# A change to a kernel

A Trainium2 kernel in raw Bass. Each change is traced through the code before it is run; then its result is given, and at the end why.

## The inputs

From the reference program:

~~~python
kernel_name = 'mk_xattn_ffn_d1_seqx_r8_f685d3'
~~~

The reference program's inputs, by name, type and shape:

~~~text
x: float32 [4, 256, 256]
ctx_512: float32 [4, 256, 64]
L0_xattn_Wq: float32 [64, 64]
L0_xattn_Wk: float32 [64, 64]
L0_xattn_gamma_raw: float32 []
L0_ffn_gate_w: float32 [8, 256]
L0_ffn_w1: float32 [8, 128, 256]
L0_ffn_w2: float32 [8, 256, 128]
L0_ffn_w3: float32 [8, 128, 256]
L0_ffn_ws1: float32 [128, 256]
L0_ffn_ws2: float32 [256, 128]
L0_ffn_ws3: float32 [128, 256]
~~~

## The kernel

This version passes the check below. Parts that the changes do not touch are left out, as marked.

~~~python
import concourse.bass as bass
from concourse import mybir
from contextlib import ExitStack
F32 = mybir.dt.float32
F32R = mybir.dt.float32r
ALU = mybir.AluOpType
ACT = mybir.ActivationFunctionType
P = 128
B = 4
N = 256
D = 256
DC = 64
HEADS = 4
T = N // P
KD = D // P
E = 8
INTER = 128
TOPK = int(N * 0.3)
SIM_SCALE = 1.0 / (float(DC // HEADS) ** 0.5 * HEADS)
LOWEST = -3.0e38
ROUNDS = (TOPK + 7) // 8
KTH = (TOPK - 1) % 8
WINDOW = 24
AIM = TOPK - WINDOW // 2 - 1
FIRST_PIVOT = 0.6
DENSITY = 118.0
FILL = 6
SLOTS = 1 + E // 2
def experts_of(slot):
    return [0] if slot == 0 else [2 * slot - 1, 2 * slot]
def attention_ffn(nc, x, ctxT, wqkT, gamma, gateT, w1t, w3t, w2t, ws1t, ws3t, ws2t, out):
    es = ExitStack()
    with es:
        def sb(name, shape, dt=F32):
            return es.enter_context(nc.sbuf_tensor(name, shape, dt))
        def pb(name):
            return es.enter_context(nc.psum_tensor(name, [P, 512], F32))
        def sem(name):
            return es.enter_context(nc.semaphore(name))
        x_sb = sb("x_sb", [P, B, T, D])
# ... lines 41 to 54 left out
        minus_half = sb("minus_half", [P, T])
        plus_half = sb("plus_half", [P, T])
        ones = sb("ones", [P, 1])
        above = sb("above", [P, T, WINDOW])
        euler = sb("euler", [P, T, E])
# ... lines 60 to 73 left out
        over = sb("over", [P, T, N])
        near = sb("near", [P, T, WINDOW])
        place = sb("place", [P, T, WINDOW])
        hit = sb("hit", [P, 1])
        hits = sb("hits", [1, 1], mybir.dt.int32)
        kth_pick = sb("kth_pick", [P, T, WINDOW])
        kth = sb("kth", [P, T])
        sig = [sb(f"sig{i}", [P, T, N]) for i in range(2)]
        masked = sb("masked", [P, T, N])
        st1 = sb("st1", [P, T, 6])
        mv1 = sb("mv1", [P, T, 2])
        var1 = sb("var1", [P, T])
        rs1 = sb("rs1", [P, T])
        c1 = sb("c1", [P, T])
        sc1 = sb("sc1", [P, T])
        mc1 = sb("mc1", [P, T])
        bi1 = sb("bi1", [P, T])
        ln1 = sb("ln1", [P, T, N])
        base = sb("base", [P, T, N])
        x1 = [sb(f"x1_{i}", [P, T, D]) for i in range(2)]
        st2 = sb("st2", [P, T, 6])
        mv2 = sb("mv2", [P, T, 2])
        var2 = sb("var2", [P, T])
        rs2 = sb("rs2", [P, T])
        z = sb("z", [P, T, D])
        z_hi = [sb(f"z_hi{i}", [P, KD, N], F32R) for i in range(2)]
        z_lo = [sb(f"z_lo{i}", [P, KD, N], F32R) for i in range(2)]
        lgx = sb("lgx", [P, T, E + FILL])
        lgT = sb("lgT", [2 * E, N])
        lgp = sb("lgp", [P, T, 2, E])
        lg8 = sb("lg8", [P, T, 8])
        take = sb("take", [P, T, 8])
        rest = sb("rest", [P, T, E + FILL])
        lgd = sb("lgd", [P, T, E])
# ... lines 108 to 120 left out
        fin = [sb(f"fin{b}", [P, T, D]) for b in range(B)]
        ps_a = pb("ps_a")
        ps_b = pb("ps_b")
        ps_h = [pb("ps_h0"), pb("ps_h1")]
        ps_u = [pb("ps_u0"), pb("ps_u1")]
        ps_c = pb("ps_c")
# ... lines 127 to 129 left out
        x_in = [sem(f"x_in{b}") for b in range(B)]
# ... lines 131 to 135 left out
        dve_self = sem("dve_self")
# ... lines 137 to 152 left out
        sim_ready = sem("sim_ready")
        sim_copied = sem("sim_copied")
        tanh_ready = sem("tanh_ready")
        sig_ready = sem("sig_ready")
        stats0_ready = sem("stats0_ready")
        step_ready = sem("step_ready")
        pivot_ready = sem("pivot_ready")
        hit_ready = sem("hit_ready")
        hits_ready = sem("hits_ready")
        fallback = [sem(f"fallback{b}") for b in range(B)]
        lgT_ready = sem("lgT_ready")
        lgT_copied = sem("lgT_copied")
        stats1_ready = sem("stats1_ready")
        norm1_done = sem("norm1_done")
        base_ready = sem("base_ready")
        masked_ready = sem("masked_ready")
        maskT_ready = sem("maskT_ready")
        x1_ready = sem("x1_ready")
        stats2_ready = sem("stats2_ready")
        rs2_ready = sem("rs2_ready")
        z_ready = sem("z_ready")
        zT_ready = sem("zT_ready")
        zhi_ready = sem("zhi_ready")
        zlo_ready = sem("zlo_ready")
        logits_ready = sem("logits_ready")
        lgd_ready = sem("lgd_ready")
        exp_ready = sem("exp_ready")
        comb_ready = sem("comb_ready")
        combT_ready = sem("combT_ready")
# ... lines 182 to 186 left out
        spread_ready = sem("spread_ready")
        gc_ready = sem("gc_ready")
        ghi_ready = sem("ghi_ready")
        glo_ready = sem("glo_ready")
        glo_last = sem("glo_last")
        down_done = sem("down_done")
        fin_ready = sem("fin_ready")
        out_done = sem("out_done")
        block = es.enter_context(nc.Block())
        @block.sync
        def _(sp):
            sp.dma_start(wqk_sb[:, :, :], wqkT).then_inc(ctx0_in, 16)
            sp.dma_start(ctx_sb[:, 0:N], ctxT[:, 0:N]).then_inc(ctx0_in, 16)
            sp.dma_start(x_sb[:, 0, :, :], x[0].rearrange("(t p) d -> p t d", p=P)).then_inc(x_in[0], 16)
            sp.dma_start(up_raw[:, 0, 0, :, :], ws1t).then_inc(w_in[0], 16)
            sp.dma_start(up_raw[:, 0, 1, :, :], ws3t).then_inc(w_in[0], 16)
            sp.dma_start(dn_raw[:, 0, :], ws2t).then_inc(w_in[0], 16)
            for s in range(1, SLOTS):
                e = 2 * s - 2
                sp.dma_start(up_raw[:, 1 + e:3 + e, 0, :, :], w1t[:, e:e + 2, :, :]).then_inc(w_in[s], 16)
                sp.dma_start(up_raw[:, 1 + e:3 + e, 1, :, :], w3t[:, e:e + 2, :, :]).then_inc(w_in[s], 16)
                sp.dma_start(dn_raw[:, 1 + e:3 + e, :], w2t[:, e:e + 2, :]).then_inc(w_in[s], 16)
                if s == 1:
                    sp.dma_start(ctx_sb[:, N:], ctxT[:, N:]).then_inc(ctx_in, 16)
            for b in range(1, B):
                sp.dma_start(x_sb[:, b, :, :], x[b].rearrange("(t p) d -> p t d", p=P)).then_inc(x_in[b], 16)
            for b in range(B):
                sp.wait_ge(fin_ready, b + 1)
                sp.dma_start(out[b].rearrange("(t p) d -> p t d", p=P), fin[b][:, :, :]).then_inc(out_done, 16)
            sp.wait_ge(out_done, 16 * B)
        @block.gpsimd
        def _(pool):
            done = [0]
            def link(ins):
                done[0] += 1
                ins.then_inc(pool_self, 1)
                pool.wait_ge(pool_self, done[0])
            def lower_up(s):
                a, z_ = 2 * s - 1, 2 * s + 1
                pool.wait_ge(w_hi, 2 * s + 1)
                nc.gpsimd.tensor_tensor(up_lo[:, a:z_], up_raw[:, a:z_], up_hi[:, a:z_].bitcast(F32),
                                        ALU.subtract).then_inc(up_lo_ready, 1)
            def lower_down(s):
                a, z_ = 2 * s - 1, 2 * s + 1
                pool.wait_ge(w_hi, 2 * s + 2)
                nc.gpsimd.tensor_tensor(dn_lo[:, a:z_], dn_raw[:, a:z_], dn_hi[:, a:z_].bitcast(F32),
                                        ALU.subtract).then_inc(dn_lo_ready, 1)
            def norm1(b):
                pool.wait_ge(stats1_ready, b + 1)
                link(nc.gpsimd.tensor_scalar(var1[:, :], mv1[:, :, 1], 1e-5, None, ALU.add))
                link(nc.gpsimd.tensor_tensor(rs1[:, :], var1[:, :], minus_half[:, :], ALU.pow))
                if b == 0:
                    pool.wait_ge(gamma_ready, 1)
                link(nc.gpsimd.tensor_scalar(c1[:, :], rs1[:, :], g_rest[:, 0:1], None, ALU.mult))
                nc.gpsimd.tensor_scalar(sc1[:, :], c1[:, :], 1.0, None, ALU.add)
                link(nc.gpsimd.tensor_tensor(mc1[:, :], mv1[:, :, 0], c1[:, :], ALU.mult))
                link(nc.gpsimd.tensor_scalar(bi1[:, :], mc1[:, :], -1.0, None, ALU.mult))
                for t in range(T):
                    last = nc.gpsimd.tensor_scalar(ln1[:, t, :], x_sb[:, b, t, :], sc1[:, t:t + 1],
                                                   bi1[:, t:t + 1], ALU.mult, ALU.add)
                last.then_inc(norm1_done, 1)
            def deviation(b):
                pool.wait_ge(stats0_ready, b + 1)
                link(nc.gpsimd.tensor_tensor(dev[:, :], mv0[:, :, 1], plus_half[:, :], ALU.pow))
                nc.gpsimd.tensor_scalar(step[:, :], dev[:, :], 1.0 / DENSITY, None, ALU.mult).then_inc(step_ready, 1)
            def sigmoid(b):
                pool.wait_ge(tanh_ready, b + 1)
                nc.gpsimd.tensor_scalar(sig[b % 2][:, :, :], sig[b % 2][:, :, :], g_quarter[:, 0:1], g_quarter[:, 0:1],
                                        ALU.mult, ALU.add).then_inc(sig_ready, 1)
            def add_masked(b):
                pool.wait_ge(norm1_done, b + 1)
                pool.wait_ge(masked_ready, T * (b + 1))
                nc.gpsimd.tensor_tensor(base[:, :, :], ln1[:, :, :], masked[:, :, :],
                                        ALU.add).then_inc(base_ready, 1)
            def norm2(b):
                pool.wait_ge(stats2_ready, b + 1)
                link(nc.gpsimd.tensor_scalar(var2[:, :], mv2[:, :, 1], 1e-5, None, ALU.add))
                nc.gpsimd.tensor_tensor(rs2[:, :], var2[:, :], minus_half[:, :], ALU.pow).then_inc(rs2_ready, 1)
            def exps(b):
                pool.wait_ge(lgd_ready, b + 1)
                nc.gpsimd.tensor_tensor(ex[:, :, :], euler[:, :, :], lgd[:, :, :], ALU.pow).then_inc(exp_ready, 1)
            def low_g(b, s):
                i = SLOTS * b + s
                w = N * len(experts_of(s))
                pool.wait_ge(ghi_ready, i + 1)
                nc.gpsimd.tensor_tensor(g_lo[i % 3][:, :w], gc[i % 2][:, :w], g_hi[i % 3][:, :w].bitcast(F32),
                                        ALU.subtract).then_inc(glo_ready, 1)
            nc.gpsimd.memset(plus_half[:, :], 0.5)
            nc.gpsimd.memset(minus_half[:, :], -0.5)
            nc.gpsimd.memset(ident[:, :], 0.0).then_inc(ident_ready, 1)
            pool.wait_ge(ident_ready, 1)
            nc.gpsimd.affine_select(out=ident[:, :], in_=ident[:, :], compare_op=ALU.not_equal, fill=1.0, base=0,
                                    pattern=[[-1, P]], channel_multiplier=1).then_inc(ident_ready, 1)
            nc.gpsimd.memset(ones[:, :], 1.0)
            nc.gpsimd.iota(above[:, :, :], pattern=[[0, T], [-1, WINDOW]], base=TOPK - 1, channel_multiplier=0,
                           allow_small_or_imprecise_dtypes=True).then_inc(above_ready, 1)
            nc.gpsimd.memset(euler[:, :, :], 2.718281828459045)
            nc.gpsimd.memset(lgx[:, :, :], LOWEST)
            nc.gpsimd.memset(take[:, :, :], LOWEST).then_inc(consts_ready, 1)
            link(nc.gpsimd.memset(pick[:, :, :], 0.0))
            for half in range(2):
                last = nc.gpsimd.affine_select(out=pick[:, :, :], in_=pick[:, :, :], compare_op=ALU.not_equal,
                                               fill=1.0, base=-E * half, pattern=[[-1, E], [0, P]],
                                               channel_multiplier=1)
# ... lines 291 to 304 left out
            for b in range(B):
# ... lines 306 to 328 left out
                if b + 2 < B:
                    norm1(b + 2)
        @block.scalar
        def _(act):
            nc.scalar.preload_act_table(ACT.Silu)
            act.dma_start(gamma_sb[:, :], gamma.partition_broadcast(P)).then_inc(gamma_in, 16)
            act.dma_start(gate_sb[:, :, :], gateT).then_inc(gate_in, 16)
            def upper_parts(s):
                ps = experts_of(s)
                a, z_ = ps[0], ps[-1] + 1
                act.wait_ge(w_in[s], 48)
                nc.scalar.activation(up_hi[:, a:z_], up_raw[:, a:z_], ACT.Copy).then_inc(w_hi, 1)
                nc.scalar.activation(dn_hi[:, a:z_], dn_raw[:, a:z_], ACT.Copy).then_inc(w_hi, 1)
            def copy_qk(b):
                act.wait_ge(qk_ready, b + 1)
                for a in range(2):
                    nc.scalar.activation(qkT[:, a, :], ps_b[a * DC:(a + 1) * DC, 0:N], ACT.Copy)\
                        .then_inc(qk_copied, 1)
            def copy_scores(b):
                v = ps_b[:, :].rearrange("p (t n) -> p t n", t=T)
                if b >= 2:
                    act.wait_ge(masked_ready, T * (b - 1))
                for t in range(T):
                    act.wait_ge(sim_ready, b + 1)
                    nc.scalar.activation(scores[b % 2][:, t, :], v[:, t, :], ACT.Copy).then_inc(sim_copied, 1)
                nc.scalar.activation(sig[b % 2][:, :, :], v, ACT.Tanh, scale=SIM_SCALE / 2).then_inc(tanh_ready, 1)
            def high_z(b):
                act.wait_ge(zT_ready, b + 1)
                if b >= 2:
                    act.wait_ge(u_ready, SLOTS * (b - 1))
                nc.scalar.activation(z_hi[b % 2][:, :, :], ps_b[:, :].rearrange("p (k n) -> p k n", k=KD),
                                     ACT.Copy).then_inc(zhi_ready, 1)
            def copy_logits(b):
                act.wait_ge(lgT_ready, b + 1)
                nc.scalar.activation(lgT[:, :], ps_a[0:2 * E, 0:N], ACT.Copy).then_inc(lgT_copied, 1)
            def copy_combT(b):
                act.wait_ge(combT_ready, b + 1)
                if b >= 1:
                    act.wait_ge(spread_ready, 4 * b)
                nc.scalar.activation(combT[:, :], ps_a[0:2 * E, 0:N], ACT.Copy).then_inc(combT_copied, 1)
            def silu(b, s):
                i = SLOTS * b + s
                w = N * len(experts_of(s))
                act.wait_ge(h_ready, i + 1)
                if i >= 2:
                    act.wait_ge(prod_ready, i - 1)
                nc.scalar.activation(sil[i % 2][:, :w], ps_h[i % 2][:, :w], ACT.Silu).then_inc(silu_ready, 1)
            def high_g(b, s):
                i = SLOTS * b + s
                w = N * len(experts_of(s))
                if s == 0:
                    act.wait_ge(prod_ready, i + 1)
                else:
                    act.wait_ge(gc_ready, 4 * b + s)
                if i >= 3:
                    act.wait_ge(down_done, i - 2)
                nc.scalar.activation(g_hi[i % 3][:, :w], gc[i % 2][:, :w], ACT.Copy).then_inc(ghi_ready, 1)
            copy_qk(0)
            copy_scores(0)
            act.wait_ge(gamma_in, 16)
            nc.scalar.activation(g_tanh[:, :], gamma_sb[:, :], ACT.Tanh, scale=0.5).then_inc(gamma_tanh, 1)
            upper_parts(0)
            copy_qk(1)
            upper_parts(1)
            copy_scores(1)
            act.wait_ge(gate_in, 16)
            nc.scalar.activation(gate_r[:, :, 0, :], gate_sb[:, :, :], ACT.Copy).then_inc(gate_hi, 1)
            upper_parts(2)
            act.wait_ge(pick_ready, 1)
            nc.scalar.activation(pick_r[:, :, :], pick[:, :, :], ACT.Copy).then_inc(pick_rounded, 1)
            upper_parts(3)
            upper_parts(4)
            high_z(0)
            for b in range(B):
                silu(b, 0)
                copy_logits(b)
                if b + 2 < B:
                    copy_qk(b + 2)
                high_g(b, 0)
                silu(b, 1)
                if b + 2 < B:
                    copy_scores(b + 2)
                silu(b, 2)
                silu(b, 3)
                copy_combT(b)
                high_g(b, 1)
                silu(b, 4)
                high_g(b, 2)
                high_g(b, 3)
                if b + 1 < B:
                    high_z(b + 1)
                high_g(b, 4)
        @block.vector
        def _(dve):
            done = [0]
            near_mark = [0] * T
            def link(ins):
                done[0] += 1
                ins.then_inc(dve_self, 1)
                dve.wait_ge(dve_self, done[0])
            def stats(src, st, mv, ready):
                for t in range(T):
                    last = nc.vector.bn_stats(st[:, t, :], src[:, t, :])
                link(last)
                for t in range(T):
                    last = nc.vector.bn_aggr(mv[:, t, :], st[:, t, :])
                last.then_inc(ready, 1)
            def norm1(b):
                dve.wait_ge(x_in[b], 16)
                if b >= 1:
                    dve.wait_ge(norm1_done, b)
                stats(x_sb[:, b], st1, mv1, stats1_ready)
            def above_pivot(b, n):
                for t in range(T):
                    last = nc.vector.tensor_scalar(over[:, t, :], scores[b % 2][:, t, :], pivot[n][:, t:t + 1], 0.0,
                                                   ALU.is_gt, ALU.add, accum_out=count[:, t:t + 1])
                return last
            def score_stats(b):
                for t in range(T):
                    dve.wait_ge(sim_copied, T * b + t + 1)
                    last = nc.vector.bn_stats(st0[:, t, :], scores[b % 2][:, t, :])
                link(last)
                for t in range(T):
                    last = nc.vector.bn_aggr(mv0[:, t, :], st0[:, t, :])
                last.then_inc(stats0_ready, 1)
            def first_pivot(b):
                dve.wait_ge(stats0_ready, b + 1)
                dve.wait_ge(step_ready, b + 1)
                link(nc.vector.scalar_tensor_tensor(pivot[0][:, :], dev[:, :], FIRST_PIVOT, mv0[:, :, 0],
                                                    ALU.mult, ALU.add))
                link(above_pivot(b, 0))
            def second_pivot(b):
                link(nc.vector.scalar_tensor_tensor(delta[:, :], count[:, :], float(AIM), step[:, :],
                                                    ALU.subtract, ALU.mult))
                link(nc.vector.tensor_tensor(pivot[1][:, :], pivot[0][:, :], delta[:, :], ALU.add))
                link(above_pivot(b, 1))
            def drop_above(b):
                link(nc.vector.scalar_tensor_tensor(left[:, :, :], over[:, :, :], LOWEST, scores[b % 2][:, :, :],
                                                    ALU.mult, ALU.add))
            def take_near(b, r):
                for t in range(T):
                    if r > 0:
                        dve.wait_ge(dve_self, near_mark[t])
                        nc.vector.match_replace(out=left[:, t, :], in_to_replace=near[:, t, 8 * r - 8:8 * r],
                                                in_values=left[:, t, :], imm_value=LOWEST).then_inc(dve_self, 1)
                        done[0] += 1
                        near_mark[t] = done[0]
                for t in range(T):
                    if r > 0:
                        dve.wait_ge(dve_self, near_mark[t])
                    nc.vector.max(near[:, t, 8 * r:8 * r + 8], left[:, t, :]).then_inc(dve_self, 1)
                    done[0] += 1
                    near_mark[t] = done[0]
            def pick_kth(b):
                dve.wait_ge(dve_self, near_mark[T - 1])
                dve.wait_ge(above_ready, 1)
                link(nc.vector.tensor_tensor(place[:, :, :], above[:, :, :],
                                             count[:, :].unsqueeze(2).broadcast_to([P, T, WINDOW]), ALU.is_equal))
                if b >= 1:
                    dve.wait_ge(hits_ready, b)
                nc.vector.tensor_reduce(hit[:, :], place[:, :, :], axis=mybir.AxisListType.XY, op=ALU.add)\
                    .then_inc(hit_ready, 1)
                last = nc.vector.tensor_tensor(kth_pick[:, :, :], near[:, :, :], place[:, :, :], ALU.mult)
                link(last)
                link(nc.vector.tensor_reduce(kth[:, :], kth_pick[:, :, :], axis=mybir.AxisListType.X, op=ALU.add))
            def check_hits(b):
                dve.wait_ge(hits_ready, b + 1)
                link(nc.vector.tensor_copy(hits[:, :], ps_a[0:1, 0:1]))
                all_hits = dve.value_load(hits[0:1, 0:1], min_val=0, max_val=N)
                with dve.If(all_hits < N):
                    n = 0
                    for r in range(ROUNDS):
                        src = scores[b % 2] if r == 0 else left
                        for t in range(T):
                            if r > 0:
                                dve.wait_ge(fallback[b], n - 1)
                            nc.vector.max(top8[:, t, :], src[:, t, :]).then_inc(fallback[b], 1)
                            n += 1
                        if r == ROUNDS - 1:
                            break
                        for t in range(T):
                            dve.wait_ge(fallback[b], n - 1)
                            nc.vector.match_replace(out=left[:, t, :], in_to_replace=top8[:, t, :],
                                                    in_values=src[:, t, :], imm_value=LOWEST)\
                                .then_inc(fallback[b], 1)
                            n += 1
                    dve.wait_ge(fallback[b], n)
                    nc.vector.tensor_copy(kth[:, :], top8[:, :, KTH]).then_inc(fallback[b], 1)
                    dve.wait_ge(fallback[b], n + 1)
            def mask(b):
                dve.wait_ge(sig_ready, b + 1)
                for t in range(T):
                    nc.vector.scalar_tensor_tensor(masked[:, t, :], scores[b % 2][:, t, :], kth[:, t:t + 1],
                                                   sig[b % 2][:, t, :], ALU.is_ge, ALU.mult).then_inc(masked_ready, 1)
            def lower_up0():
                dve.wait_ge(w_hi, 1)
                nc.vector.tensor_tensor(up_lo[:, 0], up_raw[:, 0], up_hi[:, 0].bitcast(F32),
                                        ALU.subtract).then_inc(up_lo0_ready, 1)
            def lower_down0():
                dve.wait_ge(w_hi, 2)
                nc.vector.tensor_tensor(dn_lo[:, 0], dn_raw[:, 0], dn_hi[:, 0].bitcast(F32),
                                        ALU.subtract).then_inc(dn_lo0_ready, 1)
            def residual1(b):
                dve.wait_ge(maskT_ready, b + 1)
                dve.wait_ge(base_ready, b + 1)
                if b >= 2:
                    dve.wait_ge(fin_ready, b - 1)
                nc.vector.tensor_tensor(x1[b % 2][:, :, :], base[:, :, :],
                                        ps_a[:, :].rearrange("p (t n) -> p t n", t=T), ALU.add).then_inc(x1_ready, 1)
                dve.wait_ge(x1_ready, b + 1)
                stats(x1[b % 2], st2, mv2, stats2_ready)
            def norm2(b):
                dve.wait_ge(rs2_ready, b + 1)
                dve.wait_ge(stats2_ready, b + 1)
                for t in range(T):
                    nc.vector.tensor_scalar(z[:, t, :], x1[b % 2][:, t, :], mv2[:, t, 0:1], rs2[:, t:t + 1],
                                            ALU.subtract, ALU.mult).then_inc(z_ready, 1)
            def low_z(b):
                dve.wait_ge(zhi_ready, b + 1)
                nc.vector.tensor_tensor(z_lo[b % 2][:, :, :], ps_b[:, :].rearrange("p (k n) -> p k n", k=KD),
                                        z_hi[b % 2][:, :, :].bitcast(F32), ALU.subtract).then_inc(zlo_ready, 1)
            def route_a(b):
                dve.wait_ge(logits_ready, b + 1)
                link(nc.vector.tensor_copy(lgp[:, :, :, :],
                                           ps_a[:, 0:T * 2 * E].rearrange("p (t a e) -> p t a e", t=T, a=2)))
                link(nc.vector.tensor_tensor(lgx[:, :, 0:E], lgp[:, :, 0, :], lgp[:, :, 1, :], ALU.add))
                for t in range(T):
                    last = nc.vector.max(lg8[:, t, :], lgx[:, t, 0:E])
                link(last)
                nc.vector.tensor_copy(take[:, :, 0:2], lg8[:, :, 0:2]).then_inc(dve_self, 1)
                done[0] += 1
                if b >= 1:
                    dve.wait_ge(exp_ready, b)
                nc.vector.tensor_tensor(lgd[:, :, :], lgx[:, :, 0:E], lg8[:, :, 0:1].broadcast_to([P, T, E]),
                                        ALU.subtract).then_inc(lgd_ready, 1)
                dve.wait_ge(dve_self, done[0])
                for t in range(T):
                    last = nc.vector.match_replace(out=rest[:, t, :], in_to_replace=take[:, t, :],
                                                   in_values=lgx[:, t, :], imm_value=LOWEST)
                link(last)
                link(nc.vector.tensor_tensor(chosen[:, :, :], lgx[:, :, 0:E], rest[:, :, 0:E], ALU.not_equal))
            def route_b(b):
                dve.wait_ge(exp_ready, b + 1)
                nc.vector.tensor_reduce(exs[:, :], ex[:, :, :], axis=mybir.AxisListType.X, op=ALU.add)\
                    .then_inc(dve_self, 1)
                done[0] += 1
                nc.vector.tensor_tensor(exc[:, :, :], ex[:, :, :], chosen[:, :, :], ALU.mult)
                dve.wait_ge(dve_self, done[0])
                link(nc.vector.reciprocal(exr[:, :], exs[:, :]))
                link(nc.vector.tensor_tensor(comb[:, :, :], exc[:, :, :],
                                             exr[:, :].unsqueeze(2).broadcast_to([P, T, E]), ALU.mult))
                link(nc.vector.tensor_copy(comb_r[:, :, 0, :], comb[:, :, :]))
                nc.vector.tensor_tensor(comb_r[:, :, 1, :], comb[:, :, :], comb_r[:, :, 0, :].bitcast(F32),
                                        ALU.subtract).then_inc(comb_ready, 1)
            def gate_values(b, s):
                i = SLOTS * b + s
                w = N * len(experts_of(s))
                dve.wait_ge(silu_ready, i + 1)
                dve.wait_ge(u_ready, i + 1)
                if s == 0:
                    if i >= 2:
                        dve.wait_ge(glo_ready, i - 1)
                    nc.vector.tensor_tensor(gc[i % 2][:, :w], sil[i % 2][:, :w], ps_u[i % 2][:, :w],
                                            ALU.mult).then_inc(prod_ready, 1)
                else:
                    if 4 * b + s > 2:
                        dve.wait_ge(gc_ready, 4 * b + max(s - 2, 0))
                    nc.vector.tensor_tensor(prod[i % 2][:, :w], sil[i % 2][:, :w], ps_u[i % 2][:, :w],
                                            ALU.mult).then_inc(prod_ready, 1)
            def weigh_values(b, s):
                i = SLOTS * b + s
                if i >= 2:
                    dve.wait_ge(glo_ready, i - 1)
                dve.wait_ge(prod_ready, i + 1)
                dve.wait_ge(spread_ready, 4 * b + s)
                nc.vector.tensor_tensor(gc[i % 2][:, :], prod[i % 2][:, :], ps_c[:, :], ALU.mult).then_inc(gc_ready, 1)
            def low_g(b, s):
                i = SLOTS * b + s
                dve.wait_ge(gc_ready, 4 * b + s)
                dve.wait_ge(ghi_ready, i + 1)
                nc.vector.tensor_tensor(g_lo[i % 3][:, :], gc[i % 2][:, :], g_hi[i % 3][:, :].bitcast(F32),
                                        ALU.subtract).then_inc(glo_last, 1)
            def residual2(b):
                dve.wait_ge(down_done, SLOTS * (b + 1))
                nc.vector.tensor_tensor(fin[b][:, :, :], x1[b % 2][:, :, :],
                                        ps_y[:, :].rearrange("p (t d) -> p t d", t=T), ALU.add).then_inc(fin_ready, 1)
            norm1(0)
            score_stats(0)
            dve.wait_ge(gamma_tanh, 1)
            nc.vector.tensor_scalar(g_rest[:, :], g_tanh[:, :], -0.5, 0.5, ALU.mult, ALU.add)
            nc.vector.tensor_scalar(g_quarter[:, :], g_tanh[:, :], 0.125, 0.125, ALU.mult, ALU.add)\
                .then_inc(gamma_ready, 1)
            lower_up0()
            first_pivot(0)
            second_pivot(0)
            drop_above(0)
            for r in range(WINDOW // 8):
                take_near(0, r)
            pick_kth(0)
            check_hits(0)
            mask(0)
            score_stats(1)
            dve.wait_ge(gate_hi, 1)
            nc.vector.tensor_tensor(gate_r[:, :, 1, :], gate_sb[:, :, :], gate_r[:, :, 0, :].bitcast(F32),
                                    ALU.subtract).then_inc(gate_ready, 1)
            residual1(0)
            first_pivot(1)
            norm2(0)
            second_pivot(1)
            low_z(0)
            drop_above(1)
            for b in range(B):
                if b + 1 < B:
                    take_near(b + 1, 0)
                gate_values(b, 0)
                if b + 1 < B:
                    take_near(b + 1, 1)
                if b == 0:
                    dve.wait_ge(consts_ready, 1)
                route_a(b)
                if b == 0:
                    lower_down0()
                    norm1(1)
                if b + 1 < B:
                    take_near(b + 1, 2)
                    pick_kth(b + 1)
                gate_values(b, 1)
                if b >= 1:
                    residual2(b - 1)
                if b + 1 < B:
                    check_hits(b + 1)
                route_b(b)
                if b + 1 < B:
                    mask(b + 1)
                gate_values(b, 2)
                weigh_values(b, 1)
                if b + 1 < B:
                    residual1(b + 1)
                gate_values(b, 3)
                weigh_values(b, 2)
                if b + 1 < B:
                    norm2(b + 1)
                weigh_values(b, 3)
                gate_values(b, 4)
                if b + 2 < B:
                    score_stats(b + 2)
                if b + 1 < B:
                    low_z(b + 1)
                weigh_values(b, 4)
                if b + 2 < B:
                    norm1(b + 2)
                    first_pivot(b + 2)
                    second_pivot(b + 2)
                    drop_above(b + 2)
            low_g(B - 1, SLOTS - 1)
            residual2(B - 1)
        @block.tensor
        def _(pe):
            def keep_warm(n):
                pe.wait_ge(ident_ready, 2)
                for _ in range(n):
                    nc.tensor.matmul(ps_y[:, 0:P], ident[:, :], ident[:, :], start=True, stop=True)
            def project(b):
                if b == 0:
                    pe.wait_ge(ctx0_in, 32)
                else:
                    pe.wait_ge(ctx_in, 16)
                    pe.wait_ge(tanh_ready, b)
                    if b >= 2:
                        pe.wait_ge(zlo_ready, b - 1)
                nc.tensor.matmul(ps_b[:, 0:N], wqk_sb[:, :, :].rearrange("p a c -> p (a c)"),
                                 ctx_sb[:, b * N:(b + 1) * N], start=True, stop=True).then_inc(qk_ready, 1)
            def similar(b):
                pe.wait_ge(qk_copied, 2 * b + 2)
                for t in range(T):
                    last = nc.tensor.matmul(ps_b[:, t * N:(t + 1) * N], qkT[:, 0, t * P:(t + 1) * P], qkT[:, 1, :],
                                            start=True, stop=True)
                last.then_inc(sim_ready, 1)
            def sum_hits(b):
                if b >= 1:
                    pe.wait_ge(lgd_ready, b)
                pe.wait_ge(ident_ready, 2)
                pe.wait_ge(above_ready, 1)
                pe.wait_ge(hit_ready, b + 1)
                nc.tensor.matmul(ps_a[0:1, 0:1], ones[:, :], hit[:, :], start=True, stop=True).then_inc(hits_ready, 1)
            def transpose_masked(b):
                for t in range(T):
                    pe.wait_ge(masked_ready, T * b + t + 1)
                    for j in range(T):
                        last = nc.tensor.transpose(ps_a[:, j * N + t * P:j * N + (t + 1) * P],
                                                   masked[:, t, j * P:(j + 1) * P], ident[:, :])
                last.then_inc(maskT_ready, 1)
            def transpose_z(b):
                pe.wait_ge(tanh_ready, min(b + 2, B))
                for t in range(T):
                    pe.wait_ge(z_ready, T * b + t + 1)
                    for k in range(KD):
                        last = nc.tensor.transpose(ps_b[:, k * N + t * P:k * N + (t + 1) * P],
                                                   z[:, t, k * P:(k + 1) * P], ident[:, :])
                last.then_inc(zT_ready, 1)
            def logits(b):
# ... lines 730 to 732 left out
                pe.wait_ge(zlo_ready, b + 1)
                pe.wait_ge(x1_ready, b + 1)
                n = 0
                for zz in (z_hi, z_lo):
                    for k in range(KD):
                        last = nc.tensor.matmul(ps_a[0:2 * E, 0:N], gate_r[:, k, :, :].rearrange("p a e -> p (a e)"),
                                                zz[b % 2][:, k, :], start=(n == 0), stop=(n == 2 * KD - 1))
                        n += 1
                last.then_inc(lgT_ready, 1)
            def transpose_logits(b):
                pe.wait_ge(lgT_copied, b + 1)
                for t in range(T):
                    last = nc.tensor.transpose(ps_a[:, t * 2 * E:(t + 1) * 2 * E], lgT[:, t * P:(t + 1) * P],
                                               ident[0:2 * E, 0:2 * E])
                last.then_inc(logits_ready, 1)
            def transpose_comb(b):
                pe.wait_ge(comb_ready, b + 1)
                for t in range(T):
                    last = nc.tensor.transpose(ps_a[0:2 * E, t * P:(t + 1) * P],
                                               comb_r[:, t, :, :].rearrange("p a e -> p (a e)").bitcast(F32),
                                               ident[:, :])
                last.then_inc(combT_ready, 1)
            def up(b, s):
                i = SLOTS * b + s
                if s == 0:
                    pe.wait_ge(zhi_ready, b + 1)
                if b == 0:
                    pe.wait_ge(w_hi, 2 * s + 2)
                    if s == 0:
                        pe.wait_ge(up_lo0_ready, 1)
                    else:
                        pe.wait_ge(up_lo_ready, s)
                if i >= 2:
                    pe.wait_ge(silu_ready, i - 1)
                    pe.wait_ge(prod_ready, i - 1)
                for a, (bank, ready) in enumerate(((ps_h, h_ready), (ps_u, u_ready))):
                    for n, e in enumerate(experts_of(s)):
                        dst = bank[i % 2][:, n * N:(n + 1) * N]
                        m = 0
                        for w, zz in ((up_hi, z_hi), (up_lo, z_hi), (up_hi, z_lo)):
                            if zz is z_lo:
                                pe.wait_ge(zlo_ready, b + 1)
                            for k in range(KD):
                                last = nc.tensor.matmul(dst, w[:, e, a, k, :], zz[b % 2][:, k, :],
                                                        start=(m == 0), stop=(m == 3 * KD - 1))
                                m += 1
                    last.then_inc(ready, 1)
            def spread(b, s):
                if s == 1:
                    pe.wait_ge(combT_copied, b + 1)
                if b == 0 and s == 1:
                    pe.wait_ge(pick_rounded, 1)
                if b > 0 or s > 1:
                    pe.wait_ge(gc_ready, 4 * b + s - 1)
                for n in range(2):
                    last = nc.tensor.matmul(ps_c[:, n * N:(n + 1) * N], pick_r[:, 2 * s - 2 + n, :], combT[:, :],
                                            start=True, stop=True)
                last.then_inc(spread_ready, 1)
            def down(b, s):
                i = SLOTS * b + s
                if s == 0 and b >= 1:
                    pe.wait_ge(fin_ready, b)
                if b == 0 and s == 0:
                    pe.wait_ge(dn_lo0_ready, 1)
                elif b == 0:
                    pe.wait_ge(dn_lo_ready, s)
                pe.wait_ge(ghi_ready, i + 1)
                if i == SLOTS * B - 1:
                    pe.wait_ge(glo_last, 1)
                else:
                    pe.wait_ge(glo_ready, i + 1)
                for n, e in enumerate(experts_of(s)):
                    for t in range(T):
                        tok = slice(n * N + t * P, n * N + (t + 1) * P)
                        for m, (g, w) in enumerate(((g_hi, dn_hi), (g_hi, dn_lo), (g_lo, dn_hi))):
                            last = nc.tensor.matmul(ps_y[:, t * D:(t + 1) * D], g[i % 3][:, tok], w[:, e, :],
                                                    start=(s == 0 and t == 0 and m == 0),
                                                    stop=(s == SLOTS - 1 and n == 1 and m == 2),
                                                    skip_group_check=True)
                last.then_inc(down_done, 1)
# ... lines 813 to 823 left out
            for b in range(B):
                up(b, 0)
                logits(b)
                if b >= 1:
                    down(b - 1, 3)
                if b + 2 < B:
                    project(b + 2)
                transpose_logits(b)
                up(b, 1)
                if b + 2 < B:
                    similar(b + 2)
                if b >= 1:
                    down(b - 1, 4)
                up(b, 2)
                if b + 1 < B:
                    sum_hits(b + 1)
                up(b, 3)
                transpose_comb(b)
                down(b, 0)
                spread(b, 1)
                if b + 1 < B:
                    transpose_masked(b + 1)
                up(b, 4)
                spread(b, 2)
                down(b, 1)
                spread(b, 3)
# ... lines 850 to 855 left out
def kernel(**inputs):
# ... lines 857 to 860 left out
    def up_layout(w):
        e = w.shape[0]
        return w.transpose(2, 0, 1).reshape(KD, P, e, INTER).transpose(1, 2, 0, 3)
# ... lines 864 to 878 left out
    args = [nc.dram_tensor(k, v.shape, mybir.dt.from_np(v.dtype), kind="ExternalInput").ap()
            for k, v in arrays.items()]
    args.append(nc.dram_tensor("out_x", (B, N, D), F32, kind="ExternalOutput").ap())
# ... lines 882 to 885 left out
~~~

## The check

Each version is built for the chip and then run in the instruction-level simulator with its race detector on. The run must end, and the outputs must be finite and agree with the reference within bounds. A version can fail by a data race, a semaphore race, a deadlock, NaN or inf, wrong values, a read of memory that it has not written, or a refusal by the build. The simulator fills memory that was never written with NaN and refuses most reads of bytes that still belong to an earlier tile.

## Change 1, to the kernel above

~~~diff
--- before.py
+++ after.py
@@ -80,8 +80,8 @@
         kth = sb("kth", [P, T])
         sig = [sb(f"sig{i}", [P, T, N]) for i in range(2)]
         masked = sb("masked", [P, T, N])
-        st1 = sb("st1", [P, T, 6])
-        mv1 = sb("mv1", [P, T, 2])
+        st1 = [sb(f"st1_{i}", [P, T, 6]) for i in range(2)]
+        mv1 = [sb(f"mv1_{i}", [P, T, 2]) for i in range(2)]
         var1 = sb("var1", [P, T])
         rs1 = sb("rs1", [P, T])
         c1 = sb("c1", [P, T])
@@ -95,6 +95,8 @@
         mv2 = sb("mv2", [P, T, 2])
         var2 = sb("var2", [P, T])
         rs2 = sb("rs2", [P, T])
+        mr2 = sb("mr2", [P, T])
+        bi2 = sb("bi2", [P, T])
         z = sb("z", [P, T, D])
         z_hi = [sb(f"z_hi{i}", [P, KD, N], F32R) for i in range(2)]
         z_lo = [sb(f"z_lo{i}", [P, KD, N], F32R) for i in range(2)]
@@ -159,6 +161,7 @@
         pivot_ready = sem("pivot_ready")
         hit_ready = sem("hit_ready")
         hits_ready = sem("hits_ready")
+        hits_taken = sem("hits_taken")
         fallback = [sem(f"fallback{b}") for b in range(B)]
         lgT_ready = sem("lgT_ready")
         lgT_copied = sem("lgT_copied")
@@ -198,6 +201,7 @@
             sp.dma_start(wqk_sb[:, :, :], wqkT).then_inc(ctx0_in, 16)
             sp.dma_start(ctx_sb[:, 0:N], ctxT[:, 0:N]).then_inc(ctx0_in, 16)
             sp.dma_start(x_sb[:, 0, :, :], x[0].rearrange("(t p) d -> p t d", p=P)).then_inc(x_in[0], 16)
+            sp.dma_start(x_sb[:, 1, :, :], x[1].rearrange("(t p) d -> p t d", p=P)).then_inc(x_in[1], 16)
             sp.dma_start(up_raw[:, 0, 0, :, :], ws1t).then_inc(w_in[0], 16)
             sp.dma_start(up_raw[:, 0, 1, :, :], ws3t).then_inc(w_in[0], 16)
             sp.dma_start(dn_raw[:, 0, :], ws2t).then_inc(w_in[0], 16)
@@ -208,7 +212,7 @@
                 sp.dma_start(dn_raw[:, 1 + e:3 + e, :], w2t[:, e:e + 2, :]).then_inc(w_in[s], 16)
                 if s == 1:
                     sp.dma_start(ctx_sb[:, N:], ctxT[:, N:]).then_inc(ctx_in, 16)
-            for b in range(1, B):
+            for b in range(2, B):
                 sp.dma_start(x_sb[:, b, :, :], x[b].rearrange("(t p) d -> p t d", p=P)).then_inc(x_in[b], 16)
             for b in range(B):
                 sp.wait_ge(fin_ready, b + 1)
@@ -233,13 +237,13 @@
                                         ALU.subtract).then_inc(dn_lo_ready, 1)
             def norm1(b):
                 pool.wait_ge(stats1_ready, b + 1)
-                link(nc.gpsimd.tensor_scalar(var1[:, :], mv1[:, :, 1], 1e-5, None, ALU.add))
+                link(nc.gpsimd.tensor_scalar(var1[:, :], mv1[b % 2][:, :, 1], 1e-5, None, ALU.add))
                 link(nc.gpsimd.tensor_tensor(rs1[:, :], var1[:, :], minus_half[:, :], ALU.pow))
                 if b == 0:
                     pool.wait_ge(gamma_ready, 1)
                 link(nc.gpsimd.tensor_scalar(c1[:, :], rs1[:, :], g_rest[:, 0:1], None, ALU.mult))
                 nc.gpsimd.tensor_scalar(sc1[:, :], c1[:, :], 1.0, None, ALU.add)
-                link(nc.gpsimd.tensor_tensor(mc1[:, :], mv1[:, :, 0], c1[:, :], ALU.mult))
+                link(nc.gpsimd.tensor_tensor(mc1[:, :], mv1[b % 2][:, :, 0], c1[:, :], ALU.mult))
                 link(nc.gpsimd.tensor_scalar(bi1[:, :], mc1[:, :], -1.0, None, ALU.mult))
                 for t in range(T):
                     last = nc.gpsimd.tensor_scalar(ln1[:, t, :], x_sb[:, b, t, :], sc1[:, t:t + 1],
@@ -261,7 +265,9 @@
             def norm2(b):
                 pool.wait_ge(stats2_ready, b + 1)
                 link(nc.gpsimd.tensor_scalar(var2[:, :], mv2[:, :, 1], 1e-5, None, ALU.add))
-                nc.gpsimd.tensor_tensor(rs2[:, :], var2[:, :], minus_half[:, :], ALU.pow).then_inc(rs2_ready, 1)
+                link(nc.gpsimd.tensor_tensor(rs2[:, :], var2[:, :], minus_half[:, :], ALU.pow))
+                link(nc.gpsimd.tensor_tensor(mr2[:, :], mv2[:, :, 0], rs2[:, :], ALU.mult))
+                nc.gpsimd.tensor_scalar(bi2[:, :], mr2[:, :], -1.0, None, ALU.mult).then_inc(rs2_ready, 1)
             def exps(b):
                 pool.wait_ge(lgd_ready, b + 1)
                 nc.gpsimd.tensor_tensor(ex[:, :, :], euler[:, :, :], lgd[:, :, :], ALU.pow).then_inc(exp_ready, 1)
@@ -352,6 +358,12 @@
                     act.wait_ge(sim_ready, b + 1)
                     nc.scalar.activation(scores[b % 2][:, t, :], v[:, t, :], ACT.Copy).then_inc(sim_copied, 1)
                 nc.scalar.activation(sig[b % 2][:, :, :], v, ACT.Tanh, scale=SIM_SCALE / 2).then_inc(tanh_ready, 1)
+            def norm2(b):
+                act.wait_ge(x1_ready, b + 1)
+                act.wait_ge(rs2_ready, b + 1)
+                for t in range(T):
+                    nc.scalar.activation(z[:, t, :], x1[b % 2][:, t, :], ACT.Identity, bias=bi2[:, t:t + 1],
+                                         scale=rs2[:, t:t + 1]).then_inc(z_ready, 1)
             def high_z(b):
                 act.wait_ge(zT_ready, b + 1)
                 if b >= 2:
@@ -398,6 +410,7 @@
             nc.scalar.activation(pick_r[:, :, :], pick[:, :, :], ACT.Copy).then_inc(pick_rounded, 1)
             upper_parts(3)
             upper_parts(4)
+            norm2(0)
             high_z(0)
             for b in range(B):
                 silu(b, 0)
@@ -414,6 +427,8 @@
                 high_g(b, 1)
                 silu(b, 4)
                 high_g(b, 2)
+                if b + 1 < B:
+                    norm2(b + 1)
                 high_g(b, 3)
                 if b + 1 < B:
                     high_z(b + 1)
@@ -435,9 +450,9 @@
                 last.then_inc(ready, 1)
             def norm1(b):
                 dve.wait_ge(x_in[b], 16)
-                if b >= 1:
-                    dve.wait_ge(norm1_done, b)
-                stats(x_sb[:, b], st1, mv1, stats1_ready)
+                if b >= 2:
+                    dve.wait_ge(norm1_done, b - 1)
+                stats(x_sb[:, b], st1[b % 2], mv1[b % 2], stats1_ready)
             def above_pivot(b, n):
                 for t in range(T):
                     last = nc.vector.tensor_scalar(over[:, t, :], scores[b % 2][:, t, :], pivot[n][:, t:t + 1], 0.0,
@@ -493,7 +508,8 @@
                 link(nc.vector.tensor_reduce(kth[:, :], kth_pick[:, :, :], axis=mybir.AxisListType.X, op=ALU.add))
             def check_hits(b):
                 dve.wait_ge(hits_ready, b + 1)
-                link(nc.vector.tensor_copy(hits[:, :], ps_a[0:1, 0:1]))
+                nc.vector.tensor_copy(hits[:, :], ps_c[0:1, 0:1]).then_inc(hits_taken, 1)
+                dve.wait_ge(hits_taken, b + 1)
                 all_hits = dve.value_load(hits[0:1, 0:1], min_val=0, max_val=N)
                 with dve.If(all_hits < N):
                     n = 0
@@ -537,12 +553,6 @@
                                         ps_a[:, :].rearrange("p (t n) -> p t n", t=T), ALU.add).then_inc(x1_ready, 1)
                 dve.wait_ge(x1_ready, b + 1)
                 stats(x1[b % 2], st2, mv2, stats2_ready)
-            def norm2(b):
-                dve.wait_ge(rs2_ready, b + 1)
-                dve.wait_ge(stats2_ready, b + 1)
-                for t in range(T):
-                    nc.vector.tensor_scalar(z[:, t, :], x1[b % 2][:, t, :], mv2[:, t, 0:1], rs2[:, t:t + 1],
-                                            ALU.subtract, ALU.mult).then_inc(z_ready, 1)
             def low_z(b):
                 dve.wait_ge(zhi_ready, b + 1)
                 nc.vector.tensor_tensor(z_lo[b % 2][:, :, :], ps_b[:, :].rearrange("p (k n) -> p k n", k=KD),
@@ -613,6 +623,7 @@
                 nc.vector.tensor_tensor(fin[b][:, :, :], x1[b % 2][:, :, :],
                                         ps_y[:, :].rearrange("p (t d) -> p t d", t=T), ALU.add).then_inc(fin_ready, 1)
             norm1(0)
+            norm1(1)
             score_stats(0)
             dve.wait_ge(gamma_tanh, 1)
             nc.vector.tensor_scalar(g_rest[:, :], g_tanh[:, :], -0.5, 0.5, ALU.mult, ALU.add)
@@ -633,7 +644,6 @@
                                     ALU.subtract).then_inc(gate_ready, 1)
             residual1(0)
             first_pivot(1)
-            norm2(0)
             second_pivot(1)
             low_z(0)
             drop_above(1)
@@ -648,16 +658,15 @@
                 route_a(b)
                 if b == 0:
                     lower_down0()
-                    norm1(1)
+                gate_values(b, 1)
                 if b + 1 < B:
                     take_near(b + 1, 2)
                     pick_kth(b + 1)
-                gate_values(b, 1)
                 if b >= 1:
                     residual2(b - 1)
+                route_b(b)
                 if b + 1 < B:
                     check_hits(b + 1)
-                route_b(b)
                 if b + 1 < B:
                     mask(b + 1)
                 gate_values(b, 2)
@@ -666,8 +675,6 @@
                     residual1(b + 1)
                 gate_values(b, 3)
                 weigh_values(b, 2)
-                if b + 1 < B:
-                    norm2(b + 1)
                 weigh_values(b, 3)
                 gate_values(b, 4)
                 if b + 2 < B:
@@ -705,12 +712,12 @@
                                             start=True, stop=True)
                 last.then_inc(sim_ready, 1)
             def sum_hits(b):
-                if b >= 1:
-                    pe.wait_ge(lgd_ready, b)
+                if b >= 2:
+                    pe.wait_ge(gc_ready, 4 * (b - 1))
                 pe.wait_ge(ident_ready, 2)
                 pe.wait_ge(above_ready, 1)
                 pe.wait_ge(hit_ready, b + 1)
-                nc.tensor.matmul(ps_a[0:1, 0:1], ones[:, :], hit[:, :], start=True, stop=True).then_inc(hits_ready, 1)
+                nc.tensor.matmul(ps_c[0:1, 0:1], ones[:, :], hit[:, :], start=True, stop=True).then_inc(hits_ready, 1)
             def transpose_masked(b):
                 for t in range(T):
                     pe.wait_ge(masked_ready, T * b + t + 1)
@@ -780,6 +787,7 @@
             def spread(b, s):
                 if s == 1:
                     pe.wait_ge(combT_copied, b + 1)
+                    pe.wait_ge(hits_taken, min(b + 2, B))
                 if b == 0 and s == 1:
                     pe.wait_ge(pick_rounded, 1)
                 if b > 0 or s > 1:
@@ -835,9 +843,9 @@
                 if b >= 1:
                     down(b - 1, 4)
                 up(b, 2)
+                up(b, 3)
                 if b + 1 < B:
                     sum_hits(b + 1)
-                up(b, 3)
                 transpose_comb(b)
                 down(b, 0)
                 spread(b, 1)
~~~

### Trace

1. Hunks in order.
- `st1`, `mv1` become pairs; `mr2`, `bi2` [P, T] and semaphore `hits_taken` are new.
- SP loads `x_sb[:, 1]` early; the later x loop starts at 2.
- Pool `norm1` indexes `mv1[b % 2]`. Pool `norm2` adds `mr2` and `bi2`, with `rs2_ready` now on `bi2`.
- ACT gains `norm2`, called before `high_z(0)` and between `high_g(b, 2)` and `high_g(b, 3)`. DVE `norm2` and its calls go.
- DVE `norm1` waits `norm1_done` at b - 1 from b = 2; `norm1(1)` moves to the front.
- `check_hits` reads `ps_c` and increments `hits_taken`. `gate_values(b, 1)` moves before `take_near(b + 1, 2)`, and `route_b` before `check_hits`.
- PE `sum_hits` writes `ps_c`, waits `gc_ready`, and moves after `up(b, 3)`. `spread` waits `hits_taken`.

2. x loads. x_in[1] receives one DMA of 16 and x_in[2], x_in[3] one each, so every batch is loaded once. `norm1(1)` waits `x_in[1]` at 16, and that DMA has no wait before it on SP.

3. Can the pairs `st1`, `mv1` be overwritten early? b = 0 uses slot 0, b = 1 slot 1. b = 2 returns to slot 0 after `norm1_done` at 1, incremented after Pool read `mv1[0]` in linked instructions. b = 3 waits for 2, matching slot 1. `stats1_ready` comes only from DVE, in order: 1, 2, 3, 4. Every use of the old names is indexed.

4. `stats1_ready` at 2 now arrives early. May Pool `norm1(1)` overwrite `ln1` while `add_masked(0)` reads it? Pool's call order for batch 1 is partly left out. The old order had to put `add_masked(0)` first, because `stats1_ready` at 2 came only after DVE `residual1(0)`, which waits `base_ready` at 1. Both instructions are on Pool; several linked instructions with `pool.wait_ge(pool_self, done[0])` stand between. No hazard follows.

5. Pool `norm2`: `rs2` is linked before `mr2`, `mr2` before `bi2`. `mv2[:, :, 0]` is a mean from `bn_aggr`, ordered by `stats2_ready`. `rs2_ready` on `bi2` follows the completed `rs2`. All operands are [P, T] in SBUF, legal for Pool. The result x * rs2 - mean * rs2 equals the old (x - mean) * rs2 apart from rounding.

6. ACT `norm2`: the output z is F32 in SBUF; bias and scale are [P, 1] pointer operands, which the Trainium skill's page "ScalarE: Activation LUTs" allows. It also says cheap filler functions are in every set; the back end places any load needed. `z_ready` rises by T = 2 per batch, now only from ACT, so `T * b + t + 1` in `transpose_z` still fits.

7. Are z, x1, rs2, bi2 and mv2 safe from reuse?
- z: ACT writes batch b + 1 after its own `high_z(b)`, which waited `zT_ready` at b + 1, after all PE reads.
- x1: `residual1(b + 2)` waits `fin_ready` at b + 1. That needs `down_done` of batch b, hence z_hi(b), hence `z_ready` of batch b. ACT's read of x1 is finished by then.
- rs2, bi2, mv2: `residual1(b + 1)` waits `maskT_ready` at b + 2. PE issues that after `spread(b, 1)`, whose `combT_copied` is an ACT increment behind `norm2(b)` and whose data derive from z(b). Pool's read of mv2 precedes `rs2_ready`. The removed DVE waits on `rs2_ready` and `stats2_ready` are therefore covered.

8. Does ACT block in `norm2(0)`? It needs `x1_ready` at 1 and `rs2_ready` at 1. DVE before `residual1(0)` needs `gate_hi`, `sim_copied` for batch 1 and `gamma_tanh`, all earlier on ACT. Pool weight work needs `w_hi` up to 10, all issued by `upper_parts(4)` before `norm2(0)`. DVE `low_z(0)` then gets `zhi_ready` at 1.

9. Does ACT block in `norm2(b + 1)`? It stands before `high_g(b, 3)`. Pool's order is left out, so the danger is `low_g(b, 3)` ahead of Pool `norm2(b + 1)`. In the old passing order, DVE `norm2(b + 1)` waited `rs2_ready` before `weigh_values(b, 3)`, which feeds `high_g(b, 3)`; Pool thus had to run `norm2(b + 1)` before `low_g(b, 3)`. `residual1(b + 1)` itself precedes `weigh_values(b, 2)` on DVE, hence precedes the completion of `high_g(b, 2)`. No cycle. PE `transpose_z(b + 1)` has its call left out; what ACT needs before `norm2` is `spread(b, 2)`, `up(b, 4)` and the mask transposes, all printed before the gap.

10. `ps_c` shared with the count. b = 0: `sum_hits(0)` is called in left-out lines, before any printed spread. b = 1: no `gc_ready` wait, and no spread has run in iteration 0 yet; the last access is DVE's copy of count 0, ordered by `hit_ready` at 2, since DVE increments it after `dve.wait_ge(hits_taken, 1)`. b = 2 waits `gc_ready` at 4, the last `weigh_values(0, 4)`; b = 3 waits for 8, `weigh_values(1, 4)`. So no PE write meets a DVE read of the bank.

11. The other direction: `spread(b, 1)` waits `hits_taken` at min(b + 2, 4): 2, 3, 4, 4. DVE produces exactly four. For b = 0, value 2 means count 1 was copied before spread overwrites column 0. Later spreads of the batch follow on the same PE queue. Each matmul uses `start=True`, so the bits left by the count do not accumulate.

12. `ps_a` loses the count. `transpose_comb(b)` waits `comb_ready`, after `route_a` read the logits; `transpose_masked(b + 1)` follows `combT_copied`. The removed `lgd_ready` wait protected only the old `ps_a` write. The waits at the head of `logits` are left out; nothing changed requires a new one.

13. Cycle test on PE: `up(b, 3)`, i = 5b + 3, needs `prod_ready` and `silu_ready` at 5b + 2, that is `gate_values(b, 1)`. It now precedes `pick_kth(b + 1)` and from other engines needs only `up(b, 1)` and `silu(b, 1)`. Then `sum_hits(b + 1)` gets `hit_ready` at b + 2. `residual2(b - 1)` needs `down(b - 1, 4)`, earlier on PE. `route_b(b)` needs `exps(b)`; `check_hits`, which moved behind it, formerly increased nothing another engine waits on. `spread(b, 1)` needs `check_hits(b + 1)`, which comes before every `weigh_values(b, s)`. Iteration 3 skips the count, and 4 is already reached.

14. DVE locals: `gate_values(b, 1)` waits `gc_ready` at 4b before rewriting `prod`. `hits_taken` replaces a link, so `done[0]` simply counts one less; `near_mark` values come from the same counter. `hits` is ready for `value_load` after the explicit wait, and `kth` was linked in `pick_kth`, so `mask` reads it complete.

15. Weighing: no fault found in the printed lines. The riskiest new access is the count in `ps_c`, closed by `pe.wait_ge(gc_ready, 4 * (b - 1))` and `pe.wait_ge(hits_taken, min(b + 2, B))`. Residual risk lies in Pool's left-out order and rounding near a routing tie. The forecast is a pass.

Verdict before the run: it passes the check (chance of passing: 88 in 100).

### Result

The version passed the check.

## Why change 1 passed

A near version failed with a data race:

~~~text
PsumBankConflict: PSUM bank conflict (core 0): DVE READ(ps_a) and the earlier PE WRITE(ps_a) both use PSUM bank 0, partitions 0-31, and nothing orders them: the earlier instruction is PE instruction #129 and engine DVE is only synchronized with PE instructions through #127.
Prior Instruction I-1634 :  PE Matmult out=[dt.float32@ps_a_set+128:[[512, 16], [1, 128]]] in=[dt.float32@ident_set:[[128, 128], [1, 128]], dt.float32@comb_r_set+16:[[32, 128], [1, 16]]] start_tensor_calc=True stop_tensor_calc=True is_transpose=True tile_size=(128, 32) tile_position=(0, 0)  update:S[combT_ready]++1
[cut]
~~~

From that version to this one:

~~~diff
--- before.py
+++ after.py
@@ -162,4 +162,5 @@
         hit_ready = sem("hit_ready")
         hits_ready = sem("hits_ready")
+        hits_taken = sem("hits_taken")
         fallback = [sem(f"fallback{b}") for b in range(B)]
         lgT_ready = sem("lgT_ready")
@@ -508,5 +509,6 @@
             def check_hits(b):
                 dve.wait_ge(hits_ready, b + 1)
-                link(nc.vector.tensor_copy(hits[:, :], ps_a[0:1, 0:1]))
+                nc.vector.tensor_copy(hits[:, :], ps_c[0:1, 0:1]).then_inc(hits_taken, 1)
+                dve.wait_ge(hits_taken, b + 1)
                 all_hits = dve.value_load(hits[0:1, 0:1], min_val=0, max_val=N)
                 with dve.If(all_hits < N):
@@ -711,10 +713,10 @@
                 last.then_inc(sim_ready, 1)
             def sum_hits(b):
-                if b >= 1:
-                    pe.wait_ge(lgd_ready, b)
+                if b >= 2:
+                    pe.wait_ge(gc_ready, 4 * (b - 1))
                 pe.wait_ge(ident_ready, 2)
                 pe.wait_ge(above_ready, 1)
                 pe.wait_ge(hit_ready, b + 1)
-                nc.tensor.matmul(ps_a[0:1, 0:1], ones[:, :], hit[:, :], start=True, stop=True).then_inc(hits_ready, 1)
+                nc.tensor.matmul(ps_c[0:1, 0:1], ones[:, :], hit[:, :], start=True, stop=True).then_inc(hits_ready, 1)
             def transpose_masked(b):
                 for t in range(T):
@@ -786,4 +788,5 @@
                 if s == 1:
                     pe.wait_ge(combT_copied, b + 1)
+                    pe.wait_ge(hits_taken, min(b + 2, B))
                 if b == 0 and s == 1:
                     pe.wait_ge(pick_rounded, 1)
~~~

The delicate place is the hit count's PSUM bank. This change puts `route_b(b)` before `check_hits(b + 1)`. `route_b` raises `comb_ready`, which releases PE's `transpose_comb(b)` into `ps_a`. In the near version the count still lay there, so DVE's later read of `ps_a[0:1, 0:1]` met that write. The message names this pair: a DVE READ of `ps_a` and PE instruction #129, a transpose of `comb_r` that updates `combT_ready`, in bank 0, partitions 0-31, with DVE synchronized only through #127. In the kernel before the change, `check_hits` ran before `route_b`, and its linked copy had finished before `comb_ready` could rise.

Here the count goes to `ps_c`. `pe.wait_ge(gc_ready, 4 * (b - 1))` keeps `sum_hits(2)` and `sum_hits(3)` behind `weigh_values` of batches 0 and 1, with values 4 and 8. `pe.wait_ge(hits_taken, min(b + 2, B))` keeps each batch's first spread behind the count's copy, with values 2, 3, 4, 4. `sum_hits(1)` is ordered by `hit_ready` at 2, raised after DVE waited for `hits_taken` at 1.

The deciding rule comes from the message and the PSUM page: two engines' accesses to one bank and quadrant must be ordered, whatever the address.

The trace in hindsight. The forecast was right. Steps 10 and 11 decided it: `gc_ready` at 4 and 8, and `hits_taken` at 2, 3, 4, 4 all recount, against exactly four increments. Step 13 saw `check_hits` move behind `route_b` but tested it only for a cycle. Step 12 says that `ps_a` loses the count, yet neither states that the old order was what kept `transpose_comb` off the count's bank. Steps 4 and 9 inferred Pool's order from the old waits, since those calls are left out, and step 12 left the head of `logits` open. The pass settles these doubts, and the one on rounding, for the simulator only; a chip run is not run.

To carry over. When a PSUM read moves behind an instruction that releases another engine's writer of the same bank, check what still orders the read before that write. If the value moves to another bank, check both directions there: the bank's earlier reader before the new write, and the new reader before the bank's next write.
